# A change to a kernel

A Trainium2 kernel in raw Bass. Each change is traced through the code before it is run; then its result is given, and at the end why.

## The inputs

The reference program's inputs, by name, type and shape:

~~~text
x: float32 [10000, 512]
src: int32 [20000]
dst: int32 [20000]
L0_gnn_Wl0: float32 [512, 512]
L0_gnn_bl0: float32 [512]
L0_gnn_Wr0: float32 [512, 512]
L0_gnn_a0: float32 [512]
L0_gnn_Wl1: float32 [512, 512]
L0_gnn_bl1: float32 [512]
L0_gnn_Wr1: float32 [512, 512]
L0_gnn_a1: float32 [512]
L0_gnn_Wl2: float32 [512, 512]
L0_gnn_bl2: float32 [512]
L0_gnn_Wr2: float32 [512, 512]
L0_gnn_a2: float32 [512]
L0_ffn_Wr: float32 [512, 8]
L0_ffn_br: float32 [8]
L0_ffn_W1: float32 [8, 512, 64]
L0_ffn_b1: float32 [8, 64]
L0_ffn_W2: float32 [8, 64, 512]
L0_ffn_b2: float32 [8, 512]
~~~

## The kernel

This version passes the check below. Parts that the changes do not touch are left out, as marked.

~~~python
from contextlib import ExitStack
import concourse.bass as bass
from concourse import mybir
ALU = mybir.AluOpType
ACT = mybir.ActivationFunctionType
AX = mybir.AxisListType
F32 = mybir.dt.float32
F32R = mybir.dt.float32r
BF16 = mybir.dt.bfloat16
I32 = mybir.dt.int32
U32 = mybir.dt.uint32
# ... lines 12 to 17 stand in the diff
    N, D = x.shape
    E = src.shape[0]
    X = W1.shape[0]
    F = W1.shape[2]
    C = D // P
    LAYERS = len(Wl)
    NT = -(-N // P)
    ET = -(-E // P)
    ER = E - (ET - 1) * P
    NR = N - (NT - 1) * P
    PAIRS = NT // 2
    assert D == 512 and X * F == 512 and X == 8 and NT == 2 * PAIRS + 1 and ET == 4 * PAIRS + 1
    EB = ET - P
    ZERO = ET * P
    BLOCKS = [(0, P), (1, EB)]
    def uses(slot):
# ... lines 34 to 39 stand in the diff
        def pb(name, shape, dt=F32):
            return ctx.enter_context(nc.psum_tensor(name, shape, dt))
        def sem(name):
            return ctx.enter_context(nc.semaphore(name))
        def sems(name, n):
            return [sem(f"{name}{k}") for k in range(n)]
# ... lines 46 to 61 stand in the diff
        lists = sb("lists", [P, 2 * ET])
        nodeI = sb("nodeI", [P, NT], I32)
        rdeg = sb("rdeg", [P, NT])
        small = sb("small", [P, 15])
        ixe, ixn, ixf = (small[:, k:k + n].bitcast(I32) for k, n in ((0, 4), (4, 2), (6, 4)))
        half, scrap = small[:, 10:11], small[0:1, 11:15]
        wgs = sb("wgs", [P, C, X])
        bgs = sb("bgs", [P, X])
        st = sb("st", [P, 2, 17])
        sm = sb("sm", [P, 2, 8 * X])
        LG, EX, TOP, CW, HIGH, LOW = (X * k for k in (0, 1, 2, 3, 4, 6))
        STAT, MEAN, VAR, RSTD, SHIFT, LOWEST, SUM, INV, IDX, TOPW = 0, 6, 7, 8, 9, 10, 11, 12, 13, 15
        op = sb("op", [P, 2, 8])
        LO, HI, DST, START, HEAD, BEGUN, NEXT, PREV = range(8)
        hTs0 = hTs[:, 0].rearrange("p c n -> p (c n)")
        hTs1 = hTs[:, 1].rearrange("p c n -> p (c n)")
# ... lines 78 to 84 stand in the diff
        onehot = hTs1.bitcast(BF16).rearrange("p (g n) -> p g n", g=4)
        mendM = hTs1[:, 0:2 * ET].rearrange("p (b t) -> p b t", b=2)
        openlo = [hTs1[:, 320:320 + P], outs[:, 3, 320:320 + P]]
        loT = outs[:, 3, 0:ET]
        hiT = outs[:, 3, ET:2 * ET]
        counts, colsum, starts, work = (outs[:, 2, 80 * k:80 * k + NT] for k in range(4))
        dstT = outs[:, 2, 320:320 + ET]
        def tmp(k, n=P):
            return res[:, NT - 8 + k // 4, (k % 4) * P:(k % 4) * P + n]
# ... lines 94 to 105 left out
        psT = [pb(f"psT{s}", [P, D]) for s in range(2)]
        psY = [pb(f"psY{s}", [P, D]) for s in range(2)]
        psS = [pb(f"psS{s}", [P, D]) for s in range(2)]
        psH = pb("psH", [P, D])
        psM = pb("psM", [P, D])
        ids_pad = sem("ids_pad")
        ids_in = sem("ids_in")
        const_set = sem("const_set")
# ... lines 114 to 119 stand in the diff
        lists_ps = sem("lists_ps")
        lists_set = sem("lists_set")
        plan_in = sem("plan_in")
        plan_ps = sem("plan_ps")
        plan_rp = sem("plan_rp")
        plan_hf = sem("plan_hf")
        plan_done = sem("plan_done")
        wy_in = sem("wy_in")
        wz_in = sem("wz_in")
        bvec_in = sem("bvec_in")
        avec_in = sem("avec_in")
# ... lines 131 to 134 left out
        vchain = sem("vchain")
        xn_ready = sems("xn_ready", 2)
        xT_ps = sems("xT_ps", 2)
        xT_sb = sems("xT_sb", 2)
        xT_kept = sems("xT_kept", 2)
        y_ps = sems("y_ps", 2)
        y_sb = sems("y_sb", 2)
# ... lines 142 to 148 left out
        edge_in = sems("edge_in", 4)
        hi_set = sems("hi_set", 4)
        lo_set = sems("lo_set", 4)
        sel_set = sems("sel_set", 4)
# ... lines 153 to 159 stand in the diff
        mend_g = sems("mend_g", 2)
        mend_ps = sem("mend_ps")
        mend_add = sem("mend_add")
        mend_st = sem("mend_st")
# ... lines 164 to 176 left out
        def all_turns(eng, signals, rounds, step=1):
            for slot, s in enumerate(signals):
                eng.wait_ge(s, rounds * uses(slot) * step)
        def turns(eng, n, fresh):
            if fresh:
                yield 0
            with eng.Fori(1 if fresh else 0, n) as i:
                yield i
        def each_pair(eng, step, fresh):
            for i in turns(eng, PAIRS, fresh):
# ... lines 187 to 192 stand in the diff
                    step(i, c)
            step(PAIRS, 0)
        def edge_blocks(eng):
# ... lines 196 to 202 stand in the diff
        START_SLOT = (1, 0)
        MEND_SLOT = (2, 3)
        def stored(eng, b, l):
            for g in range(4):
                n = P // 4 if b == 0 else uses(g)
                eng.wait_ge(seg_st[g], 16 * (l * uses(g) + n))
        def two_on(edges):
            return [(i, c + 2) for i, c in edges if not (isinstance(i, int) and 4 * i + c + 2 >= ET)]
        def rows_of(t, n=P):
# ... lines 212 to 217 stand in the diff
            t, s, n = at(i, c, 2)
            eng.wait_ge(read[s], rounds * uses(s) + n)
            r = NR if isinstance(t, int) and t == NT - 1 else P
            eng.dma_start(ring[0:r, s, :], x[rows_of(t, r)]).then_inc(signal[s], 16)
        @block.sync
        def _(sp):
            def load_w(buf, w, signal):
                sp.dma_start(buf[:, :, :], w.rearrange("(c p) n -> p c n", p=P)).then_inc(signal, 16)
            def load_row(buf, v, signal):
                sp.dma_start(buf[:, :], v.partition_broadcast(P)).then_inc(signal, 16)
            def store_y(i, c, k):
                t, s, n = at(i, c, 2)
                sp.wait_ge(y_sb[s], k * uses(s) + n + 1)
                sp.dma_start(y_d[rows_of(t)], outs[:, s, :]).then_inc(y_st[s], 16)
            sp.wait_ge(ids_pad, 2)
            for name, v in (("src", src), ("dst", dst)):
                sp.dma_start(int_rows(name, 0), v[0:P * P].rearrange("(t p) -> t p", p=P)).then_inc(ids_in, 16)
                sp.dma_start(int_rows(name, 1)[0:EB - 1], v[P * P:E - ER].rearrange("(t p) -> t p", p=P))\
                  .then_inc(ids_in, 16)
                sp.dma_start(int_rows(name, 1)[EB - 1:EB, 0:ER], v[E - ER:E].rearrange("(t p) -> t p", p=ER))\
                  .then_inc(ids_in, 16)
            load_w(wy, Wl[0], wy_in)
            for k in range(4):
                sp.dma_start(b2raw[k * X:(k + 1) * X, :], b2).then_inc(b2_in, 16)
            sp.wait_ge(zero_set, 1)
# ... lines 243 to 260 stand in the diff
                    stored(sp, b, l)
                    if b == 0:
                        sp.wait_ge(seg_ps[START_SLOT[b]], (l + 1) * uses(START_SLOT[b]))
                    sp.dma_start(rows[0:r, START_SLOT[b], :], starts_d[b * P:b * P + r]).then_inc(mend_in[b], 16)
# ... lines 265 to 270 stand in the diff
                if l + 1 == LAYERS:
                    sp.wait_ge(mend_st, 32 * LAYERS)
                    for c in range(2):
# ... lines 274 to 285 stand in the diff
                    load_w(wz, W2.rearrange("e f d -> (e f) d"), wz_in)
            def store_out(i, c, r=P):
                t, s, n = at(i, c, 2)
                sp.wait_ge(o_sb[s], n + 1)
                sp.dma_start(out[rows_of(t, r)], kept(t, r)).then_inc(o_st[s], 16)
            for c in (2, 3):
                load_x(sp, 0, c, outs, var_in, 1, xe_in)
            for i in turns(sp, PAIRS - 2, True):
# ... lines 294 to 301 left out
            sp.wait_ge(zero_st, 16)
        @block.gpsimd
        def _(pool):
# ... lines 305 to 311 left out
            pool.memset(hTs0[:, 0:2 * P], 1.0).then_inc(const_set, 1)
            pool.memset(hTs0[:, 2 * P:3 * P], 0.0).then_inc(const_set, 1)
# ... lines 314 to 319 left out
            pool.memset(first[0:1, :], 1.0).then_inc(const_set, 1)
# ... lines 321 to 339 left out
            def gather_edge(i, c, l):
                t, g, n = at(i, c, 4)
                used = l * uses(g) + n
                pool.wait_ge(seg_ps[g], used)
                pool.tensor_copy(ixe[:, g:g + 1], col(srcT, t)).then_inc(ix_e[g], 1)
                pool.wait_ge(ix_e[g], used + 1)
                pool.indirect_dma_start(out=rows[:, g, :], out_offset=None, in_=y_d,
                                        in_offset=bass.IndirectOffsetOnAxis(ap=ixe[:, g:g + 1], axis=0),
                                        bounds_check=i + (NT * P - 1 + c)).then_inc(edge_in[g], 16)
            def gather_node(i, c, l, read=xn_ready):
                t, s, n = at(i, c, 2)
                used = l * uses(s) + n
                pool.wait_ge(read[s], (uses(s) if read is var_in else (l + 1) * uses(s)) + n)
                pool.tensor_copy(ixn[:, s:s + 1], col(nodeI, t)).then_inc(ix_n[s], 1)
                pool.wait_ge(ix_n[s], used + 1)
# ... lines 355 to 357 left out
            for l in range(LAYERS):
# ... lines 359 to 365 left out
                for b, r in BLOCKS:
                    stored(pool, b, l)
                    g = MEND_SLOT[b]
                    pool.wait_ge(seg_ps[g], (l + 1) * uses(g))
                    last = P * P - 1 if b == 0 else ZERO
                    pool.indirect_dma_start(out=rows[0:r, g, :], out_offset=None, in_=s_d[0:last + 1],
                                            in_offset=bass.IndirectOffsetOnAxis(ap=ixf[0:r, b:b + 1], axis=0),
                                            bounds_check=last).then_inc(mend_g[b], 16)
# ... lines 374 to 387 left out
            def scale_shift(i, c):
# ... lines 389 to 391 left out
                pool.tensor_tensor(st[:, s, SHIFT:SHIFT + 1], st[:, s, MEAN:MEAN + 1], st[:, s, RSTD:RSTD + 1],
                                   ALU.mult).then_inc(shift_in[s], 1)
# ... lines 394 to 402 left out
        def _(pe):
            def transposes(dest, tile, signal=None):
                for c in range(C):
                    mm = pe.transpose(dest[:, c * P:(c + 1) * P], tile[:, c * P:(c + 1) * P], ident[:, :])
                if signal is not None:
                    mm.then_inc(signal, 1)
            def product(dest, xT, w, signal=None, last=True):
                for c in range(C):
                    mm = pe.matmul(dest, xT[:, c, :], w[:, c, :], start=(c == 0), stop=(last and c == C - 1))
                if signal is not None:
                    mm.then_inc(signal, 1)
            def turn_lists():
                pe.wait_ge(rows_set, 1)
                for b, r in BLOCKS:
                    for k, name in enumerate(("src", "lo", "hi", "head")):
                        mm = pe.transpose(psS[b][:, k * P:k * P + r], flt_rows(name, b)[0:r, :], ident[0:r, 0:r])
                    mm.then_inc(lists_ps, 1)
            def x_transpose(i, c, k):
                t, s, n = at(i, c, 2)
# ... lines 422 to 465 stand in the diff
                pe.matmul(psM[:, P:P + NT], ones, counts, start=True, stop=True)
                pe.matmul(psM[:, 2 * P:2 * P + ET], first, dstT, start=True, stop=True)
                for b, r in BLOCKS:
                    mm = pe.transpose(psH[:, (1 + b) * P:(1 + b) * P + r], openlo[b][0:r, :], ident[0:r, 0:r])
                mm.then_inc(plan_ps, 1)
            def plan_heads():
                pe.wait_ge(plan_rp, 1)
                for b, r in BLOCKS:
                    mm = pe.matmul(psS[b][0:r, 0:NT], openlo[b][:, 0:r], starts, start=True, stop=True)
# ... lines 475 to 483 stand in the diff
                before = (g + 2) % 4
                pe.wait_ge(seg_sb[before], l * uses(before) + n + (g >= 2))
                pe.wait_ge(sel_set[g], used + 1)
                pe.wait_ge(hi_set[g], used + 1)
                pe.wait_ge(lo_set[g], used + 1)
                pe.matmul(psS[g % 2][:, :], sel[:, g, :], highs[:, g, :], start=True, stop=False)
                pe.matmul(psS[g % 2][:, :], sel[:, g, :], lows[:, g, :], start=False, stop=True)\
# ... lines 491 to 499 stand in the diff
                if l == 0:
                    plan_heads()
                for node, edges in edge_blocks(pe):
                    z_product(*node, l)
# ... lines 504 to 507 left out
                for b, r in BLOCKS:
                    for kb, kr in BLOCKS[b:]:
                        pe.wait_ge(mend_in[kb], 16 * (l + 1))
                        mm = pe.matmul(psS[b][0:r, :], mendM[0:kr, kb, b * P:b * P + r],
                                       rows[0:kr, START_SLOT[kb], :], start=(kb == b), stop=(kb == 1))
                    mm.then_inc(mend_ps, 1)
# ... lines 514 to 524 stand in the diff
                product(psM[:, 0:X], xTs[:, s], wgs, lg_ps[s])
            def up(i, c):
                t, s, n = at(i, c, 2)
                pe.wait_ge(hg_sb[s], n)
                product(psY[s][:, :], xTs[:, s], wy, y_ps[s])
            def hidden_turn(i, c, first=False):
                t, s, n = at(i, c, 2)
                _, so, no = at(i, c - 1, 2)
                pe.wait_ge(hg_sb[s], n + 1)
                if not first:
                    pe.wait_ge(hT_sb[so], no + 1)
                    pe.wait_ge(cw_sb[so], no + 1)
# ... lines 537 to 540 left out
            def down(i, c, first=False):
                t, s, n = at(i, c, 2)
                _, so, no = at(i, c - 1, 2)
                if not first:
                    pe.wait_ge(o_sb[so], no + 1)
                pe.wait_ge(hT_sb[s], n + 1)
                product(psH[:, :], hTs[:, s], wz, last=False)
                pe.wait_ge(cw_sb[s], n + 1)
                pe.matmul(psH[:, :], cwT[:, s, :], b2s[:, :], start=False, stop=True).then_inc(o_ps[s], 1)
            pe.wait_ge(small_in, 32)
            x_turn(0, 0)
            all_turns(pe, z_sb, LAYERS)
            router(0, 0, True)
            pe.wait_ge(wy_in, 16 * (LAYERS + X))
# ... lines 555 to 561 stand in the diff
                    x_turn(i, c + 1)
                    router(i, c)
                    hidden_turn(i, c - 1, start)
# ... lines 565 to 575 left out
        def _(act):
            def copy(o, i_, signal):
                act.activation(o, i_, ACT.Copy).then_inc(signal, 1)
# ... lines 579 to 596 stand in the diff
                copy(highs[:, g, :], rows[:, g, :], hi_set[g])
            def take_sums(i, c, l):
                t, g, n = at(i, c, 4)
# ... lines 600 to 626 stand in the diff
                        take_sums(*e, l)
                    for e in two_on(edges)[2:]:
                        high(*e, l)
                for node, edges in edge_blocks(act):
                    block_of(node, edges)
            def take_xT(i, c):
                t, s, n = at(i, c, 2)
                act.wait_ge(xT_ps[s], LAYERS * uses(s) + n + 1)
                act.wait_ge(y_ps[s], LAYERS * uses(s) + n)
# ... lines 636 to 642 left out
            def norm(i, c):
                t, s, n = at(i, c, 2)
                act.wait_ge(shift_in[s], n + 1)
                act.activation(rows[:, 2 + s, :], kept(t), ACT.Identity, scale=st[:, s, RSTD:RSTD + 1],
                               bias=st[:, s, SHIFT:SHIFT + 1]).then_inc(xn_ready[s], 1)
# ... lines 648 to 655 left out
            act.wait_ge(mend_ps, 2 * LAYERS)
# ... lines 657 to 675 left out
        def _(dve):
            done = [0]
            def link(ins):
                done[0] += 1
                ins.then_inc(vchain, 1)
                dve.wait_ge(vchain, done[0])
            def linker(tile, per):
                k = [0]
                base = done[0]
                def one(ins):
                    k[0] += 1
                    ins.then_inc(vchain, 1)
                    dve.wait_ge(vchain, tile * per + (base + k[0]))
                    assert k[0] <= per
                return one
            def copy(o, i_):
                return dve.tensor_copy(o, i_)
            def split_dst():
                dve.wait_ge(ids_in, 96)
                for b, r in BLOCKS:
                    dve.tensor_scalar(int_rows("lo", b)[0:r], int_rows("dst", b)[0:r], P - 1, None,
                                      ALU.bitwise_and).then_inc(vchain, 1)
                    dve.tensor_scalar(int_rows("hi", b)[0:r], int_rows("dst", b)[0:r], 7, None,
                                      ALU.arith_shift_right).then_inc(vchain, 1)
                    dve.tensor_copy(flt_rows("dst", b)[0:r], int_rows("dst", b)[0:r]).then_inc(vchain, 1)
                    dve.tensor_copy(flt_rows("src", b)[0:r], int_rows("src", b)[0:r]).then_inc(vchain, 1)
                done[0] += 8
                dve.wait_ge(vchain, done[0])
            def set_heads():
                dve.wait_ge(const_set, 10)
                for b, r in BLOCKS:
                    val, dstf = flt_rows("val", b), flt_rows("dst", b)
                    dve.tensor_copy(flt_rows("lo", b)[0:r], int_rows("lo", b)[0:r]).then_inc(vchain, 1)
                    dve.tensor_copy(flt_rows("hi", b)[0:r], int_rows("hi", b)[0:r]).then_inc(vchain, 1)
                    dve.memset(val[0:r, 0:1], 0.0).then_inc(vchain, 1)
                    dve.tensor_copy(op[0:r, b, DST:DST + 1], dstf[0:r, 0:1]).then_inc(vchain, 1)
                    dve.tensor_tensor(val[0:r, 1:P], dstf[0:r, 1:P], dstf[0:r, 0:P - 1], ALU.not_equal)\
                       .then_inc(vchain, 1)
                done[0] += 10
                dve.wait_ge(vchain, done[0])
                for b, r in BLOCKS:
                    val = flt_rows("val", b)
                    dve.tensor_copy(op[0:r, b, LO:LO + 1], flt_rows("lo", b)[0:r, 0:1]).then_inc(vchain, 1)
                    dve.tensor_copy(op[0:r, b, HI:HI + 1], flt_rows("hi", b)[0:r, 0:1]).then_inc(vchain, 1)
                    dve.tensor_tensor(val[0:r, 1:P], val[0:r, 1:P], iota[0:r, 1:P], ALU.mult).then_inc(vchain, 1)
                done[0] += 6
                dve.wait_ge(vchain, done[0])
# ... lines 723 to 726 left out
                dve.sem_inc(rows_set, 1)
            def take_lists():
                dve.wait_ge(lists_ps, 2)
                for b, r in BLOCKS:
                    for k, table in enumerate((srcT[:, :], loT, hiT, headT[:, :])):
                        dve.tensor_copy(table[:, b * P:b * P + r], psS[b][:, k * P:k * P + r]).then_inc(vchain, 1)
                done[0] += 8
                dve.wait_ge(vchain, done[0])
                dve.sem_inc(lists_set, 1)
            def split_b2():
# ... lines 737 to 743 left out
                dve.scalar_tensor_tensor(b2s[:, :], b2high, is_high, b2raw, ALU.mult, ALU.add).then_inc(b2_set, 1)
# ... lines 745 to 752 left out
            def variance(s):
                var = st[:, s, VAR:VAR + 1]
                dve.tensor_scalar(var, var, EPS, None, ALU.add).then_inc(var_in[s], 1)
# ... lines 756 to 759 left out
            def norm_x_end(i, c):
# ... lines 761 to 763 left out
                dve.tensor_scalar(rows[:, 2 + s, :], rows[:, s, :], st[:, s, MEAN:MEAN + 1],
                                  st[:, s, RSTD:RSTD + 1], ALU.subtract, ALU.mult).then_inc(xn_ready[s], 1)
            def one_hot(i, c):
                t, g, n = at(i, c, 4)
                dve.wait_ge(oh_used[g], n)
                dve.tensor_scalar(onehot[:, g, 0:P], iota[:, :], col(loT, t), None, ALU.is_equal)\
                   .then_inc(oh_set[g], 1)
                dve.tensor_scalar(onehot[:, g, P:P + NT], iota[:, 0:NT], col(hiT, t), None, ALU.is_equal)\
                   .then_inc(oh_set[g], 1)
            norm_x(0, 0, link)
            split_dst()
            norm_x_end(0, 0)
            set_heads()
            norm_x(0, 1, link)
            norm_x_end(0, 1)
            take_lists()
            for c in range(4):
                one_hot(0, c)
            norm_x(0, 2, link)
            split_b2()
            done[0] -= 2 * 3
            with dve.Fori(1, PAIRS) as i:
# ... lines 786 to 793 left out
            def make_plan():
# ... lines 795 to 803 left out
                dve.sem_inc(plan_in, 1)
# ... lines 805 to 811 left out
                dve.sem_inc(plan_rp, 1)
# ... lines 813 to 830 left out
                dve.sem_inc(plan_done, 1)
            def take_z(i, c, l):
                t, s, n = at(i, c, 2)
                dve.wait_ge(z_ps[s], l * uses(s) + n + 1)
                dve.tensor_tensor(kept(t), psY[s][:, :], bvec[:, :], ALU.add).then_inc(z_sb[s], 1)
            def select(i, c, l):
                t, g, n = at(i, c, 4)
                dve.wait_ge(seg_ps[g], l * uses(g) + n)
                dve.tensor_scalar(sel[:, g, :], iota[:, :], col(headT, t), None, ALU.is_equal)\
                   .then_inc(sel_set[g], 1)
            def low(i, c, l):
                t, g, n = at(i, c, 4)
                dve.wait_ge(hi_set[g], l * uses(g) + n + 1)
                dve.tensor_tensor(lows[:, g, :], rows[:, g, :], highs[:, g, :].bitcast(F32), ALU.subtract)\
# ... lines 845 to 886 stand in the diff
                ta, _, na = at(i, c + 2, 2)
                a, v, q = rows[:, s, :], rows[:, 2 + s, :], outs[:, s, :]
                def stat(k, size=1):
                    return st[:, s, k:k + size]
                def gate(k, size=X):
                    return sm[:, s, k:k + size]
                if own:
                    dve.wait_ge(lg_ps[s], n + 1)
                    k_lg = step(dve.scalar_tensor_tensor(gate(LG), psM[:, 0:X], -1.0, bgs[:, :],
                                                         ALU.mult, ALU.subtract))
                if ahead:
                    dve.wait_ge(node_in[s], 16 * ((LAYERS - 1) * uses(s) + na + 1))
                    k_a = step(dve.scalar_tensor_tensor(a, a, col(rdeg, ta), kept(ta), ALU.mult, ALU.add))
                if own:
                    after(k_lg)
                    dve.tensor_reduce(stat(LOWEST), gate(LG), AX.X, ALU.min).then_inc(lg_sb[s], 1)
                if ahead:
                    after(k_a)
                    dve.wait_ge(xT_ps[s], LAYERS * uses(s) + na)
# ... lines 906 to 941 left out
                if own:
# ... lines 943 to 946 left out
                    dve.wait_ge(y_ps[s], LAYERS * uses(s) + n + 1)
# ... lines 948 to 955 left out
                    dve.scalar_tensor_tensor(h3, h3, 0.0, gate(CW).unsqueeze(2).to_broadcast([P, X, F]),
                                             ALU.max, ALU.mult).then_inc(hg_sb[s], 1)
                    after(k_high)
                    dve.tensor_tensor(low, twice, high, ALU.subtract).then_inc(cw_set[s], 1)
            def finish(i, c):
                t, s, n = at(i, c, 2)
                dve.wait_ge(o_ps[s], n + 1)
                dve.tensor_tensor(kept(t), psH[:, :], kept(t), ALU.add).then_inc(o_sb[s], 1)
            def numbered(turn, per, base):
                made = [0]
                def step(ins):
                    made[0] += 1
                    assert made[0] <= per
                    ins.then_inc(vchain, 1)
                    return made[0]
                def after(k):
                    dve.wait_ge(vchain, turn * per + (base + k))
# ... lines 973 to 977 left out
            dve.wait_ge(bvec_in, 16 * (LAYERS + 1))
# ... lines 979 to 1009 left out
~~~

## The check

Each version is built for the chip and then run in the instruction-level simulator with its race detector on. The run must end, and the outputs must be finite and agree with the reference within bounds. A version can fail by a data race, a semaphore race, a deadlock, NaN or inf, wrong values, a read of memory that it has not written, or a refusal by the build. The simulator fills memory that was never written with NaN and refuses most reads of bytes that still belong to an earlier tile. The race detector takes semaphore waits and drains, with what follows from them, as order. Queue order serves between TensorE's matmuls and transposes, except in the row-tile case below; on another engine it does not order a compute instruction's write after an earlier compute instruction's read, whatever the distance. It also counts as data races, when nothing orders them, two engines on one PSUM bank and 32-partition quadrant, reads included; two matmuls from different row tiles of one tiling mode into one bank and quadrant; and two Pool instructions in which different Q7 cores both read or both write the same 16 partitions, the cores being counted from each operand's start partition. A wait on an engine's compute instruction covers its earlier compute instructions. Most reads of SBUF or PSUM bytes last written under another tensor's name are refused, padding included.

## Change 1, to the kernel above

~~~diff
--- before.py
+++ after.py
@@ -12,6 +12,8 @@
 P = 128
 EPS = 1e-5
 FAR = 1 << 22
+HI_BITS = -(1 << 12)
+STEP = 2.0 ** 12
 def at(i, c, ring):
     return i * ring + c, c % ring, i + c // ring
 def build(nc, x, src, dst, Wl, bl, Wr, al, Wg, bg, W1, b1, W2, b2, out):
@@ -34,6 +36,7 @@
         return PAIRS + (slot == 0)
     y_d = nc.dram_tensor("y_rows", (NT * P, D), F32, kind="Internal").ap()
     s_d = nc.dram_tensor("sum_rows", (ET * P + 1, D), F32, kind="Internal").ap()
+    b2_d = nc.dram_tensor("b2_rows", (4 * X, D), F32, kind="Internal").ap()
     with ExitStack() as ctx:
         def sb(name, shape, dt=F32):
             return ctx.enter_context(nc.sbuf_tensor(name, shape, dt))
@@ -46,16 +49,19 @@
         res = sb("res", [P, NT, D])
         wy_at = nc.sbuf_base
         wy = sb("wy", [P, C, D])
+        wz_at = nc.sbuf_base
         wz = sb("wz", [P, C, D])
         rows_at = nc.sbuf_base
         rows = sb("rows", [P, 4, D])
+        outs_at = nc.sbuf_base
         outs = sb("outs", [P, 4, D])
-        xTs = sb("xTs", [P, 2, C, P])
+        hw_at = nc.sbuf_base
+        hw = sb("hw", [P, C, D])
         hTs_at = nc.sbuf_base
         hTs = sb("hTs", [P, 2, C, P])
+        bvec_at = nc.sbuf_base
         bvec = sb("bvec", [P, D])
-        avec = sb("avec", [P, D])
-        b2s = sb("b2s", [4 * X, D], F32R)
+        acol = sb("acol", [P, 2, C])
         ident = sb("ident", [P, P])
         iota = sb("iota", [P, P])
         lists_at = nc.sbuf_base
@@ -78,7 +84,16 @@
         srcT = lists[:, 0:ET].bitcast(I32)
         headT = lists[:, ET:2 * ET]
         cwT = nc.alloc_sbuf_tensor_at("cwT", [4 * X, 2, P], F32R, offset=lists_at)
-        highs = nc.alloc_sbuf_tensor_at("highs", [P, 4, D], F32R, offset=wy_at)
+        highs = nc.alloc_sbuf_tensor_at("highs", [P, 4, D], F32R, offset=hw_at)
+        xTs = nc.alloc_sbuf_tensor_at("xTs", [P, 2, C, P], F32, offset=hw_at)
+        b2s = nc.alloc_sbuf_tensor_at("b2s", [4 * X, D], F32R, offset=hw_at + 8 * D)
+        avec = nc.alloc_sbuf_tensor_at("avec", [P, D], F32, offset=hw_at + 12 * D)
+        w_high = nc.alloc_sbuf_tensor_at("w_high", [P, C, D], F32R, offset=wy_at)
+        w_low = nc.alloc_sbuf_tensor_at("w_low", [P, C, D], F32R, offset=wz_at)
+        w_cross = nc.alloc_sbuf_tensor_at("w_cross", [P, C, D], F32R, offset=hw_at)
+        x_high = nc.alloc_sbuf_tensor_at("x_high", [P, D], F32R, offset=hTs_at)
+        x_low = nc.alloc_sbuf_tensor_at("x_low", [P, D], F32R, offset=bvec_at)
+        x_cross = nc.alloc_sbuf_tensor_at("x_cross", [P, 2, D], F32R, offset=outs_at + 8 * D)
         lows = nc.alloc_sbuf_tensor_at("lows", [P, 4, D], F32R, offset=rows_at)
         sel = nc.alloc_sbuf_tensor_at("sel", [P, 4, P], F32R, offset=hTs_at)
         lower, ones, first = (hTs[:, 0, k, :] for k in range(3))
@@ -114,6 +129,16 @@
         small_in = sem("small_in")
         b2_in = sem("b2_in")
         b2_set = sem("b2_set")
+        b2_st = sem("b2_st")
+        b2_back = sem("b2_back")
+        acol_in = sem("acol_in")
+        parts_set = sem("parts_set")
+        xh_set = sem("xh_set")
+        xl_set = sem("xl_set")
+        xd_set = sems("xd_set", 2)
+        hh_ps = sem("hh_ps")
+        ll_ps = sem("ll_ps")
+        wide = sems("wide", 2)
         zero_set = sem("zero_set")
         zero_st = sem("zero_st")
         rows_set = sem("rows_set")
@@ -153,7 +178,6 @@
         seg_ps = sems("seg_ps", 4)
         seg_sb = sems("seg_sb", 4)
         seg_st = sems("seg_st", 4)
-        xT_back = sems("xT_back", 2)
         z_ps = sems("z_ps", 2)
         z_sb = sems("z_sb", 2)
         mend_in = sems("mend_in", 2)
@@ -187,6 +211,20 @@
                 for c in range(2):
                     step(i, c)
             step(PAIRS, 0)
+        def span(eng, first, last):
+            if eng is nc.tensor:
+                yield from range(first, last)
+            else:
+                with eng.Fori(first, last) as i:
+                    yield i
+        def each_split(eng, step):
+            for c in range(2):
+                step(0, c)
+            for i in span(eng, 1, PAIRS - 1):
+                for c in range(2):
+                    step(i, c)
+            for t in range(NT - 3, NT):
+                step(t // 2, t % 2)
         def each_four(eng, step, fresh):
             for i in turns(eng, PAIRS, fresh):
                 for c in range(4):
@@ -196,7 +234,7 @@
             yield (0, 1), [(0, 0), (0, 1)]
             yield (1, 0), [(0, 2), (0, 3)]
             yield (1, 1), [(1, 0), (1, 1)]
-            with eng.Fori(2, PAIRS) as i:
+            for i in span(eng, 2, PAIRS):
                 yield (i, 0), [(i, -2), (i, -1)]
                 yield (i, 1), [(i, 0), (i, 1)]
             yield (PAIRS, 0), [(PAIRS - 1, 2), (PAIRS - 1, 3), (PAIRS, 0)]
@@ -212,6 +250,10 @@
             return slice(t * P, t * P + n) if isinstance(t, int) else bass.ds(t * P, n)
         def kept(t, n=P):
             return res[0:n, t, :] if isinstance(t, int) else res[0:n, bass.ds(t, 1), :].rearrange("p a d -> p (a d)")
+        def part(t, c):
+            if isinstance(t, int):
+                return res[:, t, c * P:(c + 1) * P]
+            return res[:, bass.ds(t, 1), c * P:(c + 1) * P].rearrange("p a n -> p (a n)")
         def col(table, t):
             return table[:, t:t + 1] if isinstance(t, int) else table[:, bass.ds(t, 1)]
         def load_x(eng, i, c, ring, read, rounds, signal):
@@ -243,18 +285,19 @@
             sp.dma_start(s_d[ZERO:ZERO + 1], zeros[0:1, :]).then_inc(zero_st, 16)
             load_w(wz, Wr[0], wz_in)
             load_row(bvec, bl[0], bvec_in)
-            load_row(avec, al[0], avec_in)
             load_row(bgs, bg, small_in)
+            with nc.allow_non_contiguous_dma(reason="one slope a partition"):
+                for l in range(LAYERS - 1):
+                    sp.dma_start(acol[:, l, :], al[l].rearrange("(c p) -> p c", p=P)).then_inc(acol_in, 16)
             sp.dma_start(wgs[:, :, :], Wg.rearrange("(c p) n -> p c n", p=P)).then_inc(small_in, 16)
             each_pair(sp, lambda i, c: store_y(i, c, 0), True)
+            sp.wait_ge(b2_set, 1)
+            sp.dma_start(b2_d, b2s[:, :].bitcast(F32)).then_inc(b2_st, 16)
             def store_seg(i, c, l):
                 t, g, n = at(i, c, 4)
                 sp.wait_ge(seg_sb[g], l * uses(g) + n + 1)
                 sp.dma_start(s_d[rows_of(t)], outs[:, g, :]).then_inc(seg_st[g], 16)
             for l in range(LAYERS):
-                if l > 0:
-                    all_turns(sp, xn_ready, l + 1)
-                    load_row(avec, al[l], avec_in)
                 each_four(sp, lambda i, c: store_seg(i, c, l), l == 0)
                 starts_d = s_d[0:ET * P].rearrange("(t p) d -> t p d", p=P)[:, 0, :]
                 for b, r in BLOCKS:
@@ -265,6 +308,11 @@
                 if l + 1 < LAYERS:
                     load_w(wy, Wl[l + 1], wy_in)
                 else:
+                    for g in range(4):
+                        sp.wait_ge(seg_ps[g], LAYERS * uses(g))
+                    load_row(avec, al[l], avec_in)
+                    sp.wait_ge(b2_st, 16)
+                    sp.dma_start(b2s[:, :].bitcast(F32), b2_d).then_inc(b2_back, 16)
                     for e in range(X):
                         sp.dma_start(wy[:, :, e * F:(e + 1) * F], W1[e].rearrange("(c p) f -> p c f", p=P))\
                           .then_inc(wy_in, 16)
@@ -274,12 +322,14 @@
                         load_x(sp, 0, c, outs, var_in, 1, xe_in)
                 all_turns(sp, z_sb, l + 1)
                 if l + 1 < LAYERS:
-                    for i in turns(sp, PAIRS, True):
+                    for i in turns(sp, PAIRS - 1, True):
                         for c in range(2):
                             store_y(i, c, l + 1)
-                        if isinstance(i, int):
-                            load_w(wz, Wr[l + 1], wz_in)
-                            load_row(bvec, bl[l + 1], bvec_in)
+                    sp.wait_ge(ll_ps, (l + 1) * NT)
+                    load_w(wz, Wr[l + 1], wz_in)
+                    load_row(bvec, bl[l + 1], bvec_in)
+                    store_y(PAIRS - 1, 0, l + 1)
+                    store_y(PAIRS - 1, 1, l + 1)
                     store_y(PAIRS, 0, l + 1)
                 else:
                     load_row(bvec, b1.rearrange("e f -> (e f)"), bvec_in)
@@ -422,44 +472,80 @@
                 pe.wait_ge(xn_ready[s], k * uses(s) + n + 1)
                 pe.wait_ge(xT_kept[s], k * uses(s) + n)
                 transposes(psT[s], rows[:, 2 + s, :], xT_ps[s])
+            def kept_product(dest, t, w, signal):
+                for c in range(C):
+                    mm = pe.matmul(dest, part(t, c), w[:, c, :], start=(c == 0), stop=(c == C - 1))
+                mm.then_inc(signal, 1)
             def y_product(i, c, k):
                 t, s, n = at(i, c, 2)
-                pe.wait_ge(xT_sb[s], k * uses(s) + n + 1)
+                pe.wait_ge(xT_kept[s], k * uses(s) + n + 1)
                 pe.wait_ge(y_sb[s], k * uses(s) + n)
-                product(psY[s][:, :], xTs[:, s], wy, y_ps[s])
+                kept_product(psY[s][:, :], t, wy, y_ps[s])
+            def y_high(i, c, k):
+                t, s, n = at(i, c, 2)
+                pe.wait_ge(xh_set, (k - 1) * NT + t + 1)
+                pe.wait_ge(y_sb[s], k * uses(s) + n)
+                for q in range(C):
+                    mm = pe.matmul(psY[s][:, :], x_high[:, q * P:(q + 1) * P], w_high[:, q, :],
+                                   start=(q == 0), stop=False, skip_group_check=True)
+                mm.then_inc(hh_ps, 1)
+            def y_low(i, c, k):
+                t, s, n = at(i, c, 2)
+                pe.wait_ge(xl_set, (k - 1) * NT + t + 1)
+                for q in range(C):
+                    mm = pe.matmul(psY[s][:, :], x_low[:, q * P:(q + 1) * P], w_low[:, q, :],
+                                   start=False, stop=(q == C - 1), skip_group_check=True)
+                mm.then_inc(ll_ps, 1)
+            def y_cross(i, c, k):
+                t, s, n = at(i, c, 2)
+                pe.wait_ge(xd_set[s], (k - 1) * uses(s) + n + 1)
+                pe.wait_ge(wide[s], (k - 1) * uses(s) + n + 1)
+                for q in range(C):
+                    mm = pe.matmul(psY[s][:, :], x_cross[:, s, q * P:(q + 1) * P], w_cross[:, q, :],
+                                   start=False, stop=(q == C - 1), skip_group_check=True)
+                mm.then_inc(y_ps[s], 1)
             def count(i, c, start=False):
                 t, g, n = at(i, c, 4)
                 pe.wait_ge(oh_set[g], 2 * (n + 1))
                 pe.matmul(psH[:, 0:NT], onehot[:, g, 0:P], onehot[:, g, P:P + NT], start=start, stop=True,
                           skip_group_check=True).then_inc(oh_used[g], 1)
+            def first_dense():
+                x_transpose(0, 0, 0)
+                turn_lists()
+                pe.wait_ge(wy_in, 16)
+                y_product(0, 0, 0)
+                count(0, 0, True)
+                count(0, 1)
+                count(0, 2)
+                x_transpose(0, 1, 0)
+                y_product(0, 1, 0)
+                x_transpose(0, 2, 0)
+                count(0, 3)
+                count(0, 4)
+                for i in range(1, PAIRS):
+                    for c in range(2):
+                        x_transpose(i, c + 1, 0)
+                        y_product(i, c, 0)
+                        count(i, 2 * c + 1)
+                        count(i, 2 * c + 2)
+                y_product(PAIRS, 0, 0)
             def dense(k):
                 x_transpose(0, 0, k)
-                if k == 0:
-                    turn_lists()
-                else:
-                    all_turns(pe, z_sb, k)
-                pe.wait_ge(wy_in, 16 * (k + 1))
-                y_product(0, 0, k)
-                if k == 0:
-                    count(0, 0, True)
-                    count(0, 1)
-                    count(0, 2)
+                all_turns(pe, z_sb, k)
                 x_transpose(0, 1, k)
-                if k > 0:
-                    x_transpose(0, 2, k)
-                y_product(0, 1, k)
-                if k == 0:
-                    x_transpose(0, 2, k)
-                    count(0, 3)
-                    count(0, 4)
-                with pe.Fori(1, PAIRS) as i:
-                    for c in range(2):
-                        x_transpose(i, c + 1, k)
-                        y_product(i, c, k)
-                        if k == 0:
-                            count(i, 2 * c + 1)
-                            count(i, 2 * c + 2)
-                y_product(PAIRS, 0, k)
+                pe.wait_ge(parts_set, k)
+                def tile(i, c):
+                    first = isinstance(i, int) and i + c == 0
+                    last = isinstance(i, int) and 2 * i + c + 1 == NT
+                    y_high(i, c, k)
+                    if not (first or last):
+                        y_cross(i, c - 1, k)
+                    y_low(i, c, k)
+                    if not (isinstance(i, int) and 2 * i + c + 2 >= NT):
+                        x_transpose(i, c + 2, k)
+                each_split(pe, tile)
+                y_cross(PAIRS - 1, 1, k)
+                y_cross(PAIRS, 0, k)
             def plan_counts():
                 pe.wait_ge(plan_in, 1)
                 pe.matmul(psM[:, 0:NT], lower, counts, start=True, stop=True)
@@ -475,9 +561,8 @@
                 mm.then_inc(plan_hf, 1)
             def z_product(i, c, l):
                 t, s, n = at(i, c, 2)
-                pe.wait_ge(xT_back[s], l * uses(s) + n + 1)
                 pe.wait_ge(z_sb[s], l * uses(s) + n)
-                product(psY[s][:, :], xTs[:, s], wz, z_ps[s])
+                kept_product(psY[s][:, :], t, wz, z_ps[s])
             def segment_sum(i, c, l):
                 t, g, n = at(i, c, 4)
                 used = l * uses(g) + n
@@ -491,9 +576,11 @@
                   .then_inc(seg_ps[g], 1)
             pe.wait_ge(const_set, 10)
             for l in range(LAYERS):
-                dense(l)
                 if l == 0:
+                    first_dense()
                     plan_counts()
+                else:
+                    dense(l)
                 all_turns(pe, y_sb, l + 1)
                 pe.wait_ge(wz_in, 16 * (l + 1))
                 z_product(0, 0, l)
@@ -514,11 +601,11 @@
             def x_turn(i, c):
                 t, s, n = at(i, c, 2)
                 pe.wait_ge(xn_ready[s], LAYERS * uses(s) + n + 1)
-                pe.wait_ge(xT_sb[s], LAYERS * uses(s) + n)
+                pe.wait_ge(xT_sb[s], n)
                 transposes(psT[s], rows[:, 2 + s, :], xT_ps[s])
             def router(i, c, first=False):
                 t, s, n = at(i, c, 2)
-                pe.wait_ge(xT_sb[s], LAYERS * uses(s) + n + 1)
+                pe.wait_ge(xT_sb[s], n + 1)
                 _, so, no = at(i, c - 1, 2)
                 if not first:
                     pe.wait_ge(lg_sb[so], no + 1)
@@ -555,7 +642,7 @@
             up(0, 0)
             x_turn(0, 1)
             pe.wait_ge(wz_in, 16 * (LAYERS + 1))
-            pe.wait_ge(b2_set, 1)
+            pe.wait_ge(b2_back, 16)
             for i in turns(pe, PAIRS - 1, True):
                 for c in (1, 2):
                     start = isinstance(i, int) and c == 1
@@ -579,18 +666,22 @@
             def keep_xT(i, c, k):
                 t, s, n = at(i, c, 2)
                 act.wait_ge(xT_ps[s], k * uses(s) + n + 1)
-                act.wait_ge(y_ps[s], k * uses(s) + n)
-                copy(xTs[:, s].rearrange("p c n -> p (c n)"), psT[s][:, :], xT_sb[s])
-                copy(kept(t), psT[s][:, :], xT_kept[s])
+                if k == 0:
+                    copy(kept(t), psT[s][:, :], xT_kept[s])
+                    return
+                for q in range(C):
+                    x_ = act.activation(part(t, q), psT[s][:, q * P:(q + 1) * P], ACT.Prelu,
+                                        alpha=acol[:, k - 1, q:q + 1])
+                x_.then_inc(xT_kept[s], 1)
+            def widen(i, c, k):
+                t, s, n = at(i, c, 2)
+                act.wait_ge(ll_ps, (k - 1) * NT + t + 1)
+                act.activation(psY[s][:, :], psY[s][:, :], ACT.Copy, scale=1.0 + 1.0 / STEP).then_inc(wide[s], 1)
             def take_y(i, c, k):
                 t, s, n = at(i, c, 2)
                 act.wait_ge(y_ps[s], k * uses(s) + n + 1)
                 act.wait_ge(y_st[s], 16 * (k * uses(s) + n))
                 copy(outs[:, s, :], psY[s][:, :], y_sb[s])
-            def give_xT(i, c, l):
-                t, s, n = at(i, c, 2)
-                act.wait_ge(z_ps[s], l * uses(s) + n)
-                copy(xTs[:, s].rearrange("p c n -> p (c n)"), kept(t), xT_back[s])
             def high(i, c, l):
                 t, g, n = at(i, c, 4)
                 act.wait_ge(edge_in[g], 16 * (l * uses(g) + n + 1))
@@ -600,27 +691,37 @@
                 act.wait_ge(seg_ps[g], l * uses(g) + n + 1)
                 act.wait_ge(seg_st[g], 16 * (l * uses(g) + n))
                 copy(outs[:, g, :], psS[g % 2][:, :], seg_sb[g])
+            act.wait_ge(acol_in, 16 * (LAYERS - 1))
             for l in range(LAYERS):
                 if l > 0:
                     for g in range(4):
                         act.wait_ge(seg_st[g], 16 * l * uses(g))
                     all_turns(act, z_ps, l)
                 keep_xT(0, 0, l)
-                for i in turns(act, PAIRS, l == 0):
-                    for c in range(2):
-                        keep_xT(i, c + 1, l)
-                        take_y(i, c, l)
-                take_y(PAIRS, 0, l)
-                all_turns(act, xT_kept, l + 1)
-                give_xT(0, 0, l)
-                give_xT(0, 1, l)
+                if l == 0:
+                    for i in turns(act, PAIRS, True):
+                        for c in range(2):
+                            keep_xT(i, c + 1, 0)
+                            take_y(i, c, 0)
+                    act.wait_ge(b2_st, 16)
+                else:
+                    keep_xT(0, 1, l)
+                    def tile(i, c):
+                        widen(i, c, l)
+                        if not (isinstance(i, int) and 2 * i + c + 2 >= NT):
+                            keep_xT(i, c + 2, l)
+                        if not (isinstance(i, int) and 2 * i + c + 2 == NT):
+                            take_y(i, c, l)
+                        if isinstance(i, int) and 2 * i + c + 1 == NT:
+                            take_y(i, c - 1, l)
+                    each_split(act, tile)
+                if l == 0:
+                    take_y(PAIRS, 0, l)
+                all_turns(act, y_ps, l + 1)
                 all_turns(act, y_st, l + 1, 16)
                 high(0, 0, l)
                 high(0, 1, l)
                 def block_of(node, edges):
-                    i, c = node
-                    if not (isinstance(i, int) and i == PAIRS):
-                        give_xT(i, c + 1, l)
                     for e in two_on(edges)[:2]:
                         high(*e, l)
                     for e in edges:
@@ -845,42 +946,78 @@
                    .then_inc(lo_set[g], 1)
             def next_x(i, c, k):
                 t, s, n = at(i, c, 2)
-                one = linker(t, 2)
                 dve.wait_ge(node_in[s], 16 * ((k - 1) * uses(s) + n + 1))
                 dve.wait_ge(xT_ps[s], k * uses(s) + n)
-                a, v = rows[:, s, :], rows[:, 2 + s, :]
-                one(dve.scalar_tensor_tensor(a, a, col(rdeg, t), kept(t), ALU.mult, ALU.add))
-                one(dve.scalar_tensor_tensor(v, a, 0.0, avec[:, :], ALU.min, ALU.mult))
-                dve.scalar_tensor_tensor(v, a, 0.0, v, ALU.max, ALU.add).then_inc(xn_ready[s], 1)
+                dve.scalar_tensor_tensor(rows[:, 2 + s, :], rows[:, s, :], col(rdeg, t), kept(t), ALU.mult, ALU.add)\
+                   .then_inc(xn_ready[s], 1)
+            def split_x(i, c, k):
+                t, s, n = at(i, c, 2)
+                used = (k - 1) * NT + t
+                dve.wait_ge(xT_kept[s], k * uses(s) + n + 1)
+                dve.wait_ge(hh_ps, used)
+                dve.tensor_scalar(hTs0.bitcast(I32), kept(t).bitcast(I32), HI_BITS, None, ALU.bitwise_and)\
+                   .then_inc(xh_set, 1)
+                if not (isinstance(i, int) and 2 * i + c + 2 >= NT):
+                    next_x(i, c + 2, k)
+                dve.wait_ge(xh_set, used + 1)
+                dve.wait_ge(ll_ps, used)
+                dve.tensor_tensor(x_low[:, :], kept(t), hTs0, ALU.subtract).then_inc(xl_set, 1)
+                dve.wait_ge(xl_set, used + 1)
+                dve.wait_ge(y_ps[s], k * uses(s) + n)
+                dve.scalar_tensor_tensor(x_cross[:, s, :], x_low[:, :].bitcast(F32), -STEP, hTs0, ALU.mult, ALU.add)\
+                   .then_inc(xd_set[s], 1)
+            def split_w(l):
+                all_turns(dve, z_ps, l + 1)
+                for g in range(4):
+                    dve.wait_ge(seg_ps[g], (l + 1) * uses(g))
+                dve.wait_ge(wy_in, 16 * (l + 2))
+                def each_row(ins):
+                    for q in range(C):
+                        ins(q).then_inc(vchain, 1)
+                    done[0] += C
+                    dve.wait_ge(vchain, done[0])
+                def bits(buf, q):
+                    return buf[:, q, :].bitcast(I32)
+                each_row(lambda q: dve.tensor_scalar(bits(hw, q), bits(wy, q), HI_BITS, None, ALU.bitwise_and))
+                each_row(lambda q: dve.tensor_tensor(w_low[:, q, :], wy[:, q, :], hw[:, q, :], ALU.subtract))
+                each_row(lambda q: dve.scalar_tensor_tensor(w_cross[:, q, :], hw[:, q, :], -1.0 / STEP,
+                                                            w_low[:, q, :].bitcast(F32), ALU.mult, ALU.add))
+                each_row(lambda q: dve.tensor_scalar(bits(wy, q), bits(wy, q), HI_BITS, None, ALU.bitwise_and))
+                each_row(lambda q: dve.tensor_scalar(w_low[:, q, :], w_low[:, q, :].bitcast(F32), STEP, None, ALU.mult))
+                dve.sem_inc(parts_set, 1)
             for l in range(LAYERS):
                 if l == 0:
                     make_plan()
                 dve.wait_ge(bvec_in, 16 * (l + 1))
-                def part(e):
+                def take_edge(e):
                     select(*e, l)
                     low(*e, l)
                 def block_of(node, edges):
                     for e in two_on(edges)[:2]:
-                        part(e)
+                        take_edge(e)
                     take_z(*node, l)
                     for e in two_on(edges)[2:]:
-                        part(e)
+                        take_edge(e)
                 take_z(0, 0, l)
-                part((0, 0))
-                part((0, 1))
+                take_edge((0, 0))
+                take_edge((0, 1))
                 for node, edges in edge_blocks(dve):
                     block_of(node, edges)
+                if l + 1 < LAYERS:
+                    split_w(l)
                 for b, r in BLOCKS:
                     g = MEND_SLOT[b]
                     dve.wait_ge(mend_g[b], 16 * (l + 1))
                     dve.wait_ge(mend_ps, 2 * l + b + 1)
                     dve.tensor_tensor(rows[0:r, g, :], rows[0:r, g, :], psS[b][0:r, :], ALU.add)\
                        .then_inc(mend_add, 1)
-                dve.wait_ge(avec_in, 16 * (l + 1))
                 all_turns(dve, z_sb, l + 1)
                 if l + 1 < LAYERS:
-                    each_pair(dve, lambda i, c: next_x(i, c, l + 1), False)
-                    done[0] += 2 * NT
+                    next_x(0, 0, l + 1)
+                    next_x(0, 1, l + 1)
+                    each_split(dve, lambda i, c: split_x(i, c, l + 1))
+                else:
+                    dve.wait_ge(avec_in, 16)
             def experts(i, c, steps, ahead=True, own=True):
                 step, after = steps
                 t, s, n = at(i, c, 2)
~~~

### Trace

1. Hunks in order.
 - Constants HI_BITS, STEP; new DRAM tensor b2_d.
 - SBUF: hw (8192 B a partition) replaces the owned xTs, avec and b2s. highs, xTs, b2s, avec and w_cross become names over hw. w_high lies over wy, w_low over wz, x_high over hTs[:, 0], x_low over bvec, x_cross over outs slots 2 and 3.
 - Semaphores: b2_st, b2_back, acol_in, parts_set, xh_set, xl_set, xd_set, hh_ps, ll_ps and wide are added; xT_back is removed.
 - span, each_split and part are added.
 - SP: slopes, the b2 trip through DRAM, later loads of avec, wz and bvec.
 - PE: first_dense; dense built from y_high, y_low, y_cross; z_product reads kept tiles.
 - ACT: Prelu in keep_xT; widen; give_xT removed.
 - DVE: next_x shortened; split_x and split_w added.

2. Overlays in bytes. xTs takes 2*4*128*4 = 4096, so b2s at `hw_at + 8 * D` begins at 4096 and ends at 6144. avec at `12 * D` begins at 6144 and ends at 8192. highs and w_cross fill all 8192. x_cross begins 4096 bytes into outs, which is slot 2. x_high is 2048 bytes and hTs[:, 0] is 2048, so mendM in hTs[:, 1] is untouched.

3. Does highs overwrite b2s before it is saved? SP waits `b2_set`, stores to b2_d, and ACT has `act.wait_ge(b2_st, 16)` before the first `high`. The reload waits b2_st and every seg_ps, and PE waits b2_back. Closed.

4. Is the arithmetic right? PSUM after y_high and y_low holds hh + S*ll, since w_low was multiplied by STEP. widen multiplies by 1 + 1/S. y_cross adds (xh - S*xl)(wl - wh/S) = xh*wl + xl*wh - hh/S - S*ll. The sum is the full product. The accumulating matmuls add onto ACT's write because y_high with `start=(q == 0)` and its followers have set the bits; the Trainium skill's PSUM page says that ScalarE writes neither set nor clear them. The value is sound.

5. PSUM order. widen(t) waits ll_ps = t+1; y_cross(t) waits wide[s]; y_high(t+2) waits y_sb[s]. PE's work between these on psY uses the other bank. No bank conflict shows there.

6. split_w at l = 0. It waits z_ps, all seg_ps and `wy_in` 32. SP loads wy after the segment stores and mend loads, neither of which needs split_w, so no cycle is visible. Each group of four ends in a vchain wait. Writers: hw under hw, w_low under w_low, w_cross under w_cross. The high part of the weights is written by `dve.tensor_scalar(bits(wy, q), bits(wy, q), HI_BITS, ...)`, and `bits(buf, q)` is a view of wy.

7. Who writes w_high before it is read? y_high reads `w_high[:, q, :]`. The printed uses of w_high are its allocation at wy_at and that matmul. The bytes were last written under wy, by DMA and then by the bitwise instruction. w_high is a separate tensor made by alloc_sbuf_tensor_at, not a view such as hTs0.

8. The same question for x_high. y_high's stationary operand is `x_high[:, q * P:(q + 1) * P]`. split_x writes `hTs0.bitcast(I32)`, whose name is hTs. Before that, the bytes were written under sel. No printed line writes x_high. The semaphores are correct: xh_set and parts_set order the writes before the read. The check nevertheless refuses most reads of bytes last written under another tensor's name, this matmul's included.

9. Contrast with the printed accesses of the other overlays: highs is written by `copy(highs...)` and read as highs; sel and lows are written and read under their own names; x_low and x_cross too. Only w_high and x_high have writers and readers under different names. The first such read is layer 1, tile 0, q = 0, in `y_high(0, 0, 1)`.

10. Same-engine order in split_x, tile 0 then tile 1. x_cross(0) reads hTs0 and increments xd_set[0]. split_x(1) waits `xT_kept[1]` and `hh_ps` = 1, then overwrites hTs0. hh_ps = 1 follows y_high(0), which needs only xh_set = 1. xd_set[0] is awaited by PE in y_cross(0), which is issued after y_high(1), and that needs the very write in question. ACT's keep_xT(1) runs before its tile loop and does not depend on x_cross(0). So no wait covers x_cross(0)'s read before the write. DVE queue order does not count for a write after an earlier read: a data race, in tile 1.

11. Does x_low suffer the same? Its write in tile 1 comes after `dve.wait_ge(xh_set, used + 1)`, which waits on a later DVE instruction and so covers x_cross(0). Closed for DVE.

12. bvec over x_low at the layer's end. SP waits `ll_ps` = (l+1)*NT and then loads bvec. y_low(NT-1) needs xl_set, but x_cross(NT-1), which still reads x_low, is issued after that. SP's earlier store_y waits reach only tile NT-4. The DMA write is therefore unordered with that DVE read: a second race, later in the layer.

13. Remaining places. x_cross over outs slots 2 and 3: ACT waits every seg_st before keep_xT, and split_x waits xT_kept, so the old stores are done. wz is reloaded after ll_ps, when PE has finished w_low. highs follows `all_turns(act, y_ps, l + 1)`, so w_cross is finished. Prelu with a per-partition alpha is an ACTIVATE operand; the Trainium skill does not say whether a builder check limits its form.

14. Ranking. The read of w_high and x_high at y_high(0) comes on every schedule, before DVE can start tile 1, because tile 1's overwrite waits hh_ps = 1 from that same y_high. The hTs0 race of step 10 would be next, then the bvec race. The forecast is a refused read of bytes held under another tensor's name at the first split matmul of layer 1, with a data race as the alternative if that read were let through.

Verdict before the run: it reads memory that it has not written, or goes out of bounds (chance of passing: 5 in 100).

### Result

The version deadlocked.

~~~text
DeadlockException: Deadlock detected!
simulate(): machine quiescent with 17 timeline(s) still parked — deadlock:
  core 0 I-10410: parked on SemWait { wait: SyncWait { sync_type: semaphore, id: 106, ant_name: Some("b2_st"), wait_mode: sem_ge_imm, wait_value: Some(16), wait_reg: None }, receive_overhead_ns: 4 }
  core 0 I-11382: parked on SemWait { wait: SyncWait { sync_type: semaphore, id: 126, ant_name: Some("plan_hf"), wait_mode: sem_ge_imm, wait_value: Some(1), wait_reg: None }, receive_overhead_ns: 7 }
  core 0 I-119: parked on SemWait { wait: SyncWait { sync_type: semaphore, id: 151, ant_name: Some("y_sb0"), wait_mode: sem_ge_imm, wait_value: Some(40), wait_reg: None }, receive_overhead_ns: 0 }
[cut]
~~~

## Trying a fix

The visible parks form a cycle. SP waits for `y_sb0` at 40 inside `each_pair`. PAIRS is therefore 39, and this is tile 78, n + 1 = 40, produced by ACT's `take_y(PAIRS, 0, l)`. The change put ACT's wait for `b2_st` at 16 before that call, while SP issues the b2 store only after `each_pair`. PE then stays in `all_turns(pe, y_sb, 1)`, short of `plan_heads`, so the `plan_hf` waiter, likely DVE in `make_plan`, also parks. The rest is cut. The wait must follow the last `take_y` and still precede the first `high`; this keeps SP's order. Behind it stand the faults of steps 7, 8, 10 and 12, mended here too: values written under the read names, and waits covering `x_cross`'s reads.

~~~diff
--- before.py
+++ after.py
@@ -327,4 +327,5 @@
                             store_y(i, c, l + 1)
                     sp.wait_ge(ll_ps, (l + 1) * NT)
+                    all_turns(sp, xd_set, l + 1)
                     load_w(wz, Wr[l + 1], wz_in)
                     load_row(bvec, bl[l + 1], bvec_in)
@@ -484,5 +485,5 @@
             def y_high(i, c, k):
                 t, s, n = at(i, c, 2)
-                pe.wait_ge(xh_set, (k - 1) * NT + t + 1)
+                pe.wait_ge(xh_set, 2 * ((k - 1) * NT + t + 1))
                 pe.wait_ge(y_sb[s], k * uses(s) + n)
                 for q in range(C):
@@ -704,5 +705,4 @@
                             keep_xT(i, c + 1, 0)
                             take_y(i, c, 0)
-                    act.wait_ge(b2_st, 16)
                 else:
                     keep_xT(0, 1, l)
@@ -718,4 +718,5 @@
                 if l == 0:
                     take_y(PAIRS, 0, l)
+                    act.wait_ge(b2_st, 16)
                 all_turns(act, y_ps, l + 1)
                 all_turns(act, y_st, l + 1, 16)
@@ -958,13 +959,16 @@
                 dve.tensor_scalar(hTs0.bitcast(I32), kept(t).bitcast(I32), HI_BITS, None, ALU.bitwise_and)\
                    .then_inc(xh_set, 1)
+                dve.wait_ge(xh_set, 2 * used + 1)
+                dve.tensor_copy(x_high[:, :], hTs0).then_inc(xh_set, 1)
                 if not (isinstance(i, int) and 2 * i + c + 2 >= NT):
                     next_x(i, c + 2, k)
-                dve.wait_ge(xh_set, used + 1)
+                dve.wait_ge(xh_set, 2 * used + 2)
                 dve.wait_ge(ll_ps, used)
-                dve.tensor_tensor(x_low[:, :], kept(t), hTs0, ALU.subtract).then_inc(xl_set, 1)
+                dve.tensor_tensor(x_low[:, :], kept(t), x_high[:, :].bitcast(F32), ALU.subtract).then_inc(xl_set, 1)
                 dve.wait_ge(xl_set, used + 1)
                 dve.wait_ge(y_ps[s], k * uses(s) + n)
-                dve.scalar_tensor_tensor(x_cross[:, s, :], x_low[:, :].bitcast(F32), -STEP, hTs0, ALU.mult, ALU.add)\
-                   .then_inc(xd_set[s], 1)
+                dve.scalar_tensor_tensor(x_cross[:, s, :], x_low[:, :].bitcast(F32), -STEP,
+                                         x_high[:, :].bitcast(F32), ALU.mult, ALU.add).then_inc(xd_set[s], 1)
+                dve.wait_ge(xd_set[s], (k - 1) * uses(s) + n + 1)
             def split_w(l):
                 all_turns(dve, z_ps, l + 1)
@@ -981,7 +985,7 @@
                 each_row(lambda q: dve.tensor_scalar(bits(hw, q), bits(wy, q), HI_BITS, None, ALU.bitwise_and))
                 each_row(lambda q: dve.tensor_tensor(w_low[:, q, :], wy[:, q, :], hw[:, q, :], ALU.subtract))
+                each_row(lambda q: dve.tensor_copy(w_high[:, q, :], hw[:, q, :]))
                 each_row(lambda q: dve.scalar_tensor_tensor(w_cross[:, q, :], hw[:, q, :], -1.0 / STEP,
                                                             w_low[:, q, :].bitcast(F32), ALU.mult, ALU.add))
-                each_row(lambda q: dve.tensor_scalar(bits(wy, q), bits(wy, q), HI_BITS, None, ALU.bitwise_and))
                 each_row(lambda q: dve.tensor_scalar(w_low[:, q, :], w_low[:, q, :].bitcast(F32), STEP, None, ALU.mult))
                 dve.sem_inc(parts_set, 1)
~~~

SP can now finish tile 78's store and issue the b2 store before ACT waits for it, and no `high` precedes `b2_st`. The high parts are copied under `w_high` and `x_high`; their low 12 bits are already clear. `xh_set` now counts two a tile, with both users adjusted. The added `xd_set` waits order reuse of `hTs0` and `bvec`. The main risk is code not reached before the deadlock: Prelu with a column of slopes, the accumulation, or another unordered access. Chance of passing: 62 in 100.

The patched version stopped with an error in the simulator.

~~~text
NotImplementedError: the simulator doesn't model ACTIVATE function Prelu
~~~

### A second try, on top of the first

The run now stops at another fault: the deadlock message is gone, and a function that it hid is reached. The message names `ACT.Prelu`, which the change put in `keep_xT` for k > 0; the simulator has no model of it. Layer 0 only copies, so the first run parked before any Prelu. The repair has to supply max(x, 0) + a * min(x, 0), one slope to a partition after the transpose, from modelled operations. ACT takes one tensor, so the sum belongs on DVE, in `split_x`, which already waits `xT_kept` and owns `hTs0` after `hh_ps`. ACT copies psT as in layer 0; DVE puts min in `hTs0`, max in place, then adds slope times min for each quarter. The `acol_in` wait moves to DVE with the reader.

~~~diff
--- before.py
+++ after.py
@@ -668,11 +668,5 @@
                 t, s, n = at(i, c, 2)
                 act.wait_ge(xT_ps[s], k * uses(s) + n + 1)
-                if k == 0:
-                    copy(kept(t), psT[s][:, :], xT_kept[s])
-                    return
-                for q in range(C):
-                    x_ = act.activation(part(t, q), psT[s][:, q * P:(q + 1) * P], ACT.Prelu,
-                                        alpha=acol[:, k - 1, q:q + 1])
-                x_.then_inc(xT_kept[s], 1)
+                copy(kept(t), psT[s][:, :], xT_kept[s])
             def widen(i, c, k):
                 t, s, n = at(i, c, 2)
@@ -693,5 +687,4 @@
                 act.wait_ge(seg_st[g], 16 * (l * uses(g) + n))
                 copy(outs[:, g, :], psS[g % 2][:, :], seg_sb[g])
-            act.wait_ge(acol_in, 16 * (LAYERS - 1))
             for l in range(LAYERS):
                 if l > 0:
@@ -957,4 +950,11 @@
                 dve.wait_ge(xT_kept[s], k * uses(s) + n + 1)
                 dve.wait_ge(hh_ps, used)
+                one = linker(t, 3)
+                one(dve.tensor_scalar(hTs0, kept(t), 0.0, None, ALU.min))
+                one(dve.tensor_scalar(kept(t), kept(t), 0.0, None, ALU.max))
+                for q in range(C):
+                    x_ = dve.scalar_tensor_tensor(part(t, q), hTs0[:, q * P:(q + 1) * P], acol[:, k - 1, q:q + 1],
+                                                  part(t, q), ALU.mult, ALU.add)
+                one(x_)
                 dve.tensor_scalar(hTs0.bitcast(I32), kept(t).bitcast(I32), HI_BITS, None, ALU.bitwise_and)\
                    .then_inc(xh_set, 1)
@@ -976,4 +976,5 @@
                     dve.wait_ge(seg_ps[g], (l + 1) * uses(g))
                 dve.wait_ge(wy_in, 16 * (l + 2))
+                dve.wait_ge(acol_in, 16 * (LAYERS - 1))
                 def each_row(ins):
                     for q in range(C):
@@ -1021,4 +1022,5 @@
                     next_x(0, 1, l + 1)
                     each_split(dve, lambda i, c: split_x(i, c, l + 1))
+                    done[0] += 3 * NT
                 else:
                     dve.wait_ge(avec_in, 16)
~~~

No Prelu remains, and the operations that replace it have forms already used in the kernel. Three counted `vchain` steps a tile order min before max, max before the four sums, and those before the bitwise write; `done` grows by 3 * NT a layer to match. PE reads the kept tile only after `y_sb`, which follows the split. What remains at risk is what has still not run: accumulation onto widened PSUM, the overlays, and races in left-out lines. Chance of passing: 66 in 100.

The patched version passed the check.

The passing run confirms that the cycle is gone and nothing else stops the check; the patched version was not run on a chip. The patch cures the deadlock. It gives up ACT's Prelu: DVE applies the slopes, and waits for each `x_cross`. The name and race mends were not tested alone. The copies into `x_high` and `w_high` leave the same values at the same addresses as the change did, so they meet only the check's rule on names. "PE reads the kept tile only after `y_sb`" fails in layer 0, where `y_product` waits `xT_kept`. The `plan_hf` waiter rests on left-out lines.

## Why change 1 failed

The rule: ACT and SP each run their instructions in order, so a wait holds back everything behind it. Before the change b2s had memory of its own, so it was not saved to DRAM and ACT had no such wait. The Trainium skill's page on debugging hangs names unsatisfiable semaphore waits as a cause, so a chip would hang too.

The second rule is the check's: a function that the simulator does not model stops the run. Before the change `keep_xT` only copied, and the slopes were applied on DVE. That message shows no fault on a chip.

The trace in hindsight. Step 3 went wrong. It quoted `act.wait_ge(b2_st, 16)` "before the first `high`" and closed, checking only that the wait protects b2s. It did not ask what the wait holds back: `take_y(PAIRS, 0, l)`. Listing what SP must finish before the b2 store, `step(PAIRS, 0)` included, would have shown the cycle.

Step 13 asked of Prelu only whether the builder limits its form. The build let it through and the simulator refused it.

Step 14 called the refused read certain on every schedule, but the failing version never reaches layer 1. The name mismatch of steps 7 and 8 is in the code; its refusal was not run. The patched version writes those bytes as `x_high[:, :]` and `w_high[:, q, :]`.

The races of steps 10 and 12 were not run either. In the patched version DVE waits for `xd_set[s]` at the end of `split_x`, and SP runs `all_turns(sp, xd_set, l + 1)` before it loads bvec.

To carry over. When a wait is added to an engine, list everything that the queue giving the signal must pass before it gives it, and check that none of it needs, directly or through other engines, an instruction standing behind the new wait.
